# A change to a kernel

A Trainium2 kernel in raw Bass. Each change is traced through the code before it is run; then its result is given, and at the end why.

## The inputs

From the reference program:

~~~python
kernel_name = 'mk_gnn_resnorm_d1_gnn_r64_321fbf'
_drawn_inputs = setup_inputs
def setup_inputs(seed: int=0):
    np.random.seed(seed)
    _w = jnp.asarray
    def _rec_inputs():
        import jax
        import jax.numpy as jnp
        _gk = jax.random.key(seed)
        x = -0.000202 + 1 * jax.random.normal(jax.random.fold_in(_gk, 1), (100000, 256), jnp.float32)
        src = jax.random.randint(jax.random.fold_in(_gk, 2), (25000,), 0, 100000, jnp.int32)
        dst = jnp.minimum((100000 * jax.random.uniform(jax.random.fold_in(_gk, 3), (25000,)) ** 2.0).astype(jnp.int32), 99999)
        _o = jnp.argsort(dst, stable=True)
        src = src[_o]
        dst = dst[_o]
        return (x, src, dst)
    x, src, dst = _rec_inputs()
    def _L0_gnn_setup():
        import jax, jax.numpy as jnp
        import numpy as np
        N_NODES = 25000
        N_EDGES = 6250
        D = 256
        key = jax.random.key(seed)
        k1, k2, k3, k4, k5 = jax.random.split(key, 5)
        feat = jax.random.normal(k1, (N_NODES, D), dtype=jnp.float32)
        src = jax.random.randint(k2, (N_EDGES,), 0, N_NODES, dtype=jnp.int32)
        dst = jax.random.randint(k3, (N_EDGES,), 0, N_NODES, dtype=jnp.int32)
        a = float(np.sqrt(6.0 / (D + D)))
        W1 = jax.random.uniform(k4, (D, D), minval=-a, maxval=a, dtype=jnp.float32)
        W2 = jax.random.uniform(k5, (D, D), minval=-a, maxval=a, dtype=jnp.float32)
        b = jnp.zeros((D,), dtype=jnp.float32)
        return {'feat': feat, 'W1': W1, 'W2': W2, 'b': b, 'src': src, 'dst': dst}
    _L0_gnn_all = _L0_gnn_setup()
    _L0_gnn_in = {k: v for k, v in _L0_gnn_all.items() if k in ('W1', 'W2', 'b')}
    del _L0_gnn_all
    return {'x': x, 'src': src, 'dst': dst, 'L0_gnn_W1': _L0_gnn_in['W1'], 'L0_gnn_W2': _L0_gnn_in['W2'], 'L0_gnn_b': _L0_gnn_in['b']}
def setup_inputs(seed=0):
    import zlib
    import numpy as np
    out = dict(_drawn_inputs(seed))
    spreads = {'L0_gnn_b': (0.0, 0.1)}
    factors = {}
    for name, (base, spread) in spreads.items():
        noise = np.random.default_rng([zlib.crc32(name.encode()), seed]).standard_normal(out[name].shape)
        drawn = base * np.exp(spread * noise) if base else spread * noise
        out[name] = jnp.asarray(drawn.astype(out[name].dtype))
    for name, factor in factors.items():
        out[name] = (out[name] * factor).astype(out[name].dtype)
    return out
~~~

## The kernel

This version passes the check below.

~~~python
def gnn_resnorm(nc, x, src, dst, w1, w2, b, out):
    from contextlib import ExitStack
    import concourse.bass as bass
    from concourse import mybir
    F32, F16, I32 = mybir.dt.float32, mybir.dt.float16, mybir.dt.int32
    ALU = mybir.AluOpType
    ACT = mybir.ActivationFunctionType
    P = 128
    N, D = x.shape
    E = src.shape[0]
    KB = D // P
    TILES = -(-E // P)
    TOP = P
    REST = TILES - TOP
    E_LAST = E - (TILES - 1) * P
    HI = -(-N // P)
    HH = HI // 2
    TABLE = P * HI
    PAD_SRC = TABLE - 1
    PAD_DST = 150000
    SKIP = 1 << 18
    LN_EPS = 1e-5
    SLOPE = 0.01
    R = 8
    ROWS = P * R
    CHUNKS = N // ROWS
    LEFT = N - CHUNKS * ROWS
    RL = 7
    PL = LEFT // RL
    STEPS = CHUNKS + 1
    NX = 6
    D0 = 2
    DPASSES = (CHUNKS - D0) // NX
    D1 = D0 + DPASSES * NX
    LK = TILES // STEPS
    assert HI == 2 * HH and PL * RL == LEFT and LK * STEPS == TILES
    ER = 8
    EPASSES = TILES // ER - 1
    E0 = 4
    E1 = E0 + ER * EPASSES
    G0 = ER
    G1 = G0 + ER * EPASSES
    AHEAD = 4
    SCATTER_LAG = 8
    x_chunks = x[0:CHUNKS * ROWS, :].rearrange("(c p r) d -> c p (r d)", p=P, r=R)
    o_chunks = out[0:CHUNKS * ROWS, :].rearrange("(c p r) d -> c p (r d)", p=P, r=R)
    x_left = x[CHUNKS * ROWS:N, :].rearrange("(p r) d -> p (r d)", r=RL)
    o_left = out[CHUNKS * ROWS:N, :].rearrange("(p r) d -> p (r d)", r=RL)
    table = nc.dram_tensor("degree_root_table", (TABLE, 1), F32).ap()
    keys = nc.dram_tensor("edge_keys", (1 + TILES * P,), F32).ap()
    ctx = ExitStack()
    with ctx:
        def sb(name, shape, dt=F32):
            return ctx.enter_context(nc.sbuf_tensor(name, shape, dt))
        def pb(name, shape, dt=F32):
            return ctx.enter_context(nc.psum_tensor(name, shape, dt))
        def sem(name):
            return ctx.enter_context(nc.semaphore(name))
        def sems(name, n):
            return [sem(f"{name}{k}") for k in range(n)]
        ident = sb("ident", [P, P])
        iota_i = sb("iota_i", [P, HI], I32)
        iota_h = sb("iota_h", [P, HI], F16)
        w_sb = sb("w_sb", [P, 2, KB, D])
        brow = sb("brow", [1, D])
        ones = sb("ones", [1, P])
        eps = sb("eps", [P, 1])
        minus1 = sb("minus1", [1, 1])
        cst = sb("cst", [P, 1, D])
        bb = sb("bb", [P, D])
        cjunk = sb("cjunk", [P, D])
        cn = sb("cn", [P, 4])
        rows_i = sb("rows_i", [P, 3, 2, P], I32)
        rows_f = sb("rows_f", [P, 3, 2, P])
        cols = sb("cols", [P, 3, TILES])
        cols_i = sb("cols_i", [P, 2, TILES], I32)
        hilo_i = sb("hilo_i", [P, 2, 2, TILES], I32)
        hilo = sb("hilo", [P, 2, 2, TILES])
        tix_f = sb("tix_f", [P, TILES, 2])
        tix = sb("tix", [P, TILES, 2], I32)
        same = sb("same", [P, TILES])
        rix_f = sb("rix_f", [P, TILES, 2])
        rix = sb("rix", [P, TILES, 2], I32)
        weight = sb("weight", [P, TILES])
        oh_lo = sb("oh_lo", [P, 2, P], F16)
        oh_hi = sb("oh_hi", [P, 2, HI], F16)
        root = sb("root", [P, HI])
        xy = sb("xy", [P, NX, R, D])
        bst = sb("bst", [P, 2, R, 6])
        mv = sb("mv", [P, NX, R, 2])
        std = sb("std", [P, NX, R])
        rstd = sb("rstd", [P, NX, R])
        nmr = sb("nmr", [P, NX, R])
        lk_ix = sb("lk_ix", [P, 2, LK, 2], I32)
        lk_v = sb("lk_v", [P, 2, LK, 2])
        lk_p = sb("lk_p", [P, LK])
        xs = sb("xs", [P, ER, D])
        xd = sb("xd", [P, ER, D])
        gix = sb("gix", [P, ER, 2], I32)
        six = sb("six", [P, 4, 1], I32)
        kr = sb("kr", [P, 4, 1 + P])
        match = sb("match", [P, 2, P])
        goes_on = sb("goes_on", [P, 2, P])
        tsum = sb("tsum", [P, 2, KB, P])
        ab = sb("ab", [P, 2, 2, KB, P])
        z = sb("z", [P, 4, D])
        lr = sb("lr", [P, 4, D])
        sq = sb("sq", [P, 2, D])
        ss = sb("ss", [P, 4, 2])
        nr = sb("nr", [P, 4, 2])
        y = sb("y", [P, 4, D])
        est = sb("est", [P, 4, 6])
        emv = sb("emv", [P, 4, 2])
        esd = sb("esd", [P, 4, 2])
        eo = sb("eo", [P, 4, D])
        hist = [pb(f"hist{k}", [P, 512]) for k in range(2)]
        ps_t = [pb(f"ps_t{k}", [P, 512]) for k in range(2)]
        ps_x = [pb(f"ps_x{k}", [P, 512]) for k in range(2)]
        ps_e = [pb(f"ps_e{k}", [P, 512]) for k in range(2)]
        s_zero = sem("s_zero")
        s_ident = sem("s_ident")
        s_iota = sem("s_iota")
        s_go = sem("s_go")
        s_rows = sem("s_rows")
        s_bias = sem("s_bias")
        s_w = sem("s_w")
        s_setup = sem("s_setup")
        s_rows_f = sem("s_rows_f")
        s_keys = sem("s_keys")
        s_cols = sem("s_cols")
        s_cols_read = sem("s_cols_read")
        s_csq = sem("s_csq")
        s_cready = sem("s_cready")
        s_onehot = sem("s_onehot")
        s_hist = sem("s_hist")
        s_clip = sem("s_clip")
        s_root = sem("s_root")
        s_table = sem("s_table")
        s_load = sems("s_load", NX)
        s_store = sems("s_store", NX)
        s_added = sem("s_added")
        s_bst = sem("s_bst")
        s_var = sem("s_var")
        s_std = sem("s_std")
        s_recip = sem("s_recip")
        s_rstd = sem("s_rstd")
        s_normed = sem("s_normed")
        s_lkix = sem("s_lkix")
        s_lk = sems("s_lk", 2)
        s_lkp = sem("s_lkp")
        s_weight = sem("s_weight")
        s_gix = sem("s_gix")
        s_rowsin = sems("s_rowsin", ER)
        s_kr = sems("s_kr", 4)
        s_match = sem("s_match")
        s_tt = sem("s_tt")
        s_xt = sem("s_xt")
        s_tsum = sem("s_tsum")
        s_ab = sem("s_ab")
        s_emb = sem("s_emb")
        s_z = sem("s_z")
        s_leaky = sem("s_leaky")
        s_sq = sem("s_sq")
        s_norm = sem("s_norm")
        s_clamp = sem("s_clamp")
        s_unit = sem("s_unit")
        s_y = sem("s_y")
        s_est = sem("s_est")
        s_evar = sem("s_evar")
        s_esd = sem("s_esd")
        s_ers = sem("s_ers")
        s_eo = sem("s_eo")
        s_scat = sems("s_scat", 4)
        block = ctx.enter_context(nc.Block())
        def lap(n, k, i, off):
            return (n // k) * i + off // k
        def parts(c):
            return (PL, RL) if isinstance(c, int) and c == CHUNKS else (P, R)
        @block.sync
        def _(sp):
            def load(i, off):
                c, slot = NX * i + off, off % NX
                pc, rc = parts(c)
                if off >= NX or not isinstance(i, int):
                    sp.wait_ge(s_store[slot], 16 * lap(NX, NX, i, off))
                sp.dma_start(xy[0:pc, slot, 0:rc, :].rearrange("p r d -> p (r d)"),
                             x_left if pc == PL else x_chunks[c]).then_inc(s_load[slot], 16)
            def store(i, off):
                c, slot = NX * i + off, off % NX
                pc, rc = parts(c)
                sp.wait_ge(s_normed, c + 1)
                sp.dma_start(o_left if pc == PL else o_chunks[c],
                             xy[0:pc, slot, 0:rc, :].rearrange("p r d -> p (r d)")).then_inc(s_store[slot], 16)
            def load_keys(i, off):
                t = ER * i + off
                if off >= 4 or not isinstance(i, int):
                    sp.wait_ge(s_match, t - 3)
                sp.dma_start(kr[:, off % 4, :],
                             keys[bass.ds(t * P, 1 + P)].rearrange("(o e) -> o e", o=1).to_broadcast([P, 1 + P])
                             ).then_inc(s_kr[off % 4], 16)
            sp.wait_ge(s_zero, 1)
            for k, (vec, first) in enumerate(((src, 0), (dst, 0), (dst, 1))):
                full = (TILES - 1) * P
                sp.dma_start(rows_i[:, k, 0, :], vec[first:first + TOP * P].rearrange("(t e) -> t e", e=P)).then_inc(s_rows, 16)
                sp.dma_start(rows_i[0:REST - 1, k, 1, :],
                             vec[first + TOP * P:first + full].rearrange("(t e) -> t e", e=P)).then_inc(s_rows, 16)
                sp.dma_start(rows_i[REST - 1:REST, k, 1, 0:E_LAST - first],
                             vec[first + full:E].rearrange("(o e) -> o e", o=1)).then_inc(s_rows, 16)
            sp.dma_start(bb[:, :], b.rearrange("(o d) -> o d", o=1).to_broadcast([P, D])).then_inc(s_bias, 16)
            for c in range(3):
                load(0, c)
            sp.dma_start(brow[:, :], b.rearrange("(o d) -> o d", o=1)).then_inc(s_w, 16)
            sp.dma_start(w_sb[:, 0, :, :], w1.rearrange("(k p) n -> p k n", p=P)).then_inc(s_w, 16)
            sp.dma_start(w_sb[:, 1, :, :], w2.rearrange("(k p) n -> p k n", p=P)).then_inc(s_w, 16)
            sp.wait_ge(s_rows_f, 1)
            sp.dma_start(keys[0:1].rearrange("(o e) -> o e", o=1), minus1[:, :]).then_inc(s_keys, 16)
            sp.dma_start(keys[1:1 + TOP * P].rearrange("(t e) -> t e", e=P), rows_f[:, 1, 0, :]).then_inc(s_keys, 16)
            sp.dma_start(keys[1 + TOP * P:1 + TILES * P].rearrange("(t e) -> t e", e=P),
                         rows_f[0:REST, 1, 1, :]).then_inc(s_keys, 16)
            sp.wait_ge(s_root, 1)
            sp.dma_start(table.rearrange("(l h) o -> l (h o)", h=HI), root[:, :]).then_inc(s_table, 16)
            for c in range(D0):
                load(0, c + 3)
                if c >= 1:
                    store(0, c - 1)
            with sp.Fori(0, DPASSES) as i:
                for u in range(NX):
                    load(i, D0 + u + 3)
                    store(i, D0 + u - 1)
            for c in range(D1, STEPS + 1):
                if c + 3 < STEPS:
                    load(0, c + 3)
                store(0, c - 1)
            sp.wait_ge(s_keys, 48)
            for t in range(E0):
                load_keys(0, t)
            with sp.Fori(0, EPASSES) as i:
                for u in range(ER):
                    load_keys(i, E0 + u)
            for t in range(E1, TILES):
                load_keys(0, t)
        @block.gpsimd
        def _(pool):
            nc.gpsimd.memset(rows_i[:, 0, :, :], PAD_SRC)
            nc.gpsimd.memset(rows_i[:, 1, :, :], PAD_DST)
            nc.gpsimd.memset(rows_i[:, 2, :, :], PAD_DST + 1)
            nc.gpsimd.memset(minus1[:, :], -1.0)
            nc.gpsimd.memset(ones[:, :], 1.0)
            nc.gpsimd.memset(eps[:, :], LN_EPS)
            nc.gpsimd.memset(ident[:, :], 0.0).then_inc(s_zero, 1)
            pool.wait_ge(s_zero, 1)
            nc.gpsimd.affine_select(out=ident[:, :], in_=ident[:, :], compare_op=ALU.not_equal, fill=1.0,
                                    base=0, pattern=[[-1, P]], channel_multiplier=1).then_inc(s_ident, 1)
            nc.gpsimd.iota(iota_i[:, :], pattern=[[1, HI]], base=0, channel_multiplier=0).then_inc(s_iota, 1)
            nc.gpsimd.memset(lk_v[:, :, :, :], 1.0)
            nc.gpsimd.memset(xs[:, :, :], 0.0)
            nc.gpsimd.memset(xd[:, :, :], 0.0).then_inc(s_zero, 1)
            def look_up(i, off):
                c, slot = NX * i + off, off % 2
                pool.wait_ge(s_lkix, c + 1)
                pool.sem_inc(s_go)
                for j in range(LK):
                    for k in range(2):
                        nc.gpsimd.indirect_dma_start(
                            lk_v[:, slot, j, k:k + 1], None, table,
                            bass.IndirectOffsetOnAxis(ap=lk_ix[:, slot, j, k:k + 1], axis=0),
                            bounds_check=last_entry, oob_is_err=False).then_inc(s_lk[slot], 16)
            last_entry = pool.to_reg(TABLE - 1)
            last_row = pool.to_reg(N - 1)
            pool.wait_ge(s_zero, 2)
            pool.wait_ge(s_table, 16)
            for c in range(D0):
                look_up(0, c)
            with pool.Fori(0, DPASSES) as i:
                for u in range(NX):
                    look_up(i, D0 + u)
            for c in range(D1, STEPS):
                look_up(0, c)
            def gather(i, off):
                t, slot = ER * i + off, off % ER
                pool.wait_ge(s_gix, t + 1)
                if off >= ER or not isinstance(i, int):
                    pool.wait_ge(s_y, t - ER + 1)
                    pool.wait_ge(s_tt, t - ER + 1)
                pool.sem_inc(s_go)
                for k, buf in enumerate((xs, xd)):
                    nc.gpsimd.indirect_dma_start(
                        buf[:, slot, :], None, x,
                        bass.IndirectOffsetOnAxis(ap=gix[:, slot, k:k + 1], axis=0),
                        bounds_check=last_row, oob_is_err=False).then_inc(s_rowsin[slot], 16)
            def scatter(i, off):
                t, slot = ER * i + off, off % 4
                pool.wait_ge(s_eo, t + 1)
                pool.sem_inc(s_go)
                nc.gpsimd.indirect_dma_start(
                    out, bass.IndirectOffsetOnAxis(ap=six[:, slot, 0:1], axis=0), eo[:, slot, :], None,
                    bounds_check=last_row, oob_is_err=False).then_inc(s_scat[slot], 16)
            for t in range(SCATTER_LAG):
                gather(0, t)
            for slot in range(NX):
                pool.wait_ge(s_store[slot], 16 * (-(-(STEPS - slot) // NX)))
            for t in range(SCATTER_LAG, G0):
                gather(0, t)
                scatter(0, t - SCATTER_LAG)
            with pool.Fori(0, EPASSES) as i:
                for u in range(ER):
                    gather(i, G0 + u)
                    scatter(i, G0 + u - SCATTER_LAG)
            for t in range(G1, TILES + SCATTER_LAG):
                if t < TILES:
                    gather(0, t)
                scatter(0, t - SCATTER_LAG)
            for slot in range(4):
                pool.wait_ge(s_scat[slot], 16 * (TILES // 4))
        @block.scalar
        def _(act):
            act.wait_ge(s_setup, 1)
            nc.scalar.activation(cjunk[:, :], cst[:, 0, :], ACT.Square, accum_out=cn[:, 0:1]).then_inc(s_csq, 1)
            act.wait_ge(s_csq, 1)
            nc.scalar.activation(cn[:, 1:2], cn[:, 0:1], ACT.Sqrt).then_inc(s_csq, 1)
            act.wait_ge(s_clip, 1)
            nc.scalar.activation(root[:, :], root[:, :], ACT.Sqrt).then_inc(s_root, 1)
            def dense_std(i, off):
                c, slot = NX * i + off, off % NX
                pc, rc = parts(c)
                act.wait_ge(s_var, c + 1)
                nc.scalar.activation(std[0:pc, slot, 0:rc], mv[0:pc, slot, 0:rc, 1], ACT.Sqrt,
                                     bias=eps[0:pc, :]).then_inc(s_std, 1)
            def dense_norm(i, off):
                c, slot = NX * i + off, off % NX
                pc, rc = parts(c)
                act.wait_ge(s_rstd, c + 1)
                for r in range(rc):
                    last = nc.scalar.activation(xy[0:pc, slot, r, :], xy[0:pc, slot, r, :], ACT.Identity,
                                                scale=rstd[0:pc, slot, r:r + 1], bias=nmr[0:pc, slot, r:r + 1])
                last.then_inc(s_normed, 1)
            dense_std(0, 0)
            for c in range(1, D0):
                dense_std(0, c)
                dense_norm(0, c - 1)
            with act.Fori(0, DPASSES) as i:
                for u in range(NX):
                    dense_std(i, D0 + u)
                    dense_norm(i, D0 + u - 1)
            for c in range(D1, STEPS):
                dense_std(0, c)
                dense_norm(0, c - 1)
            dense_norm(0, STEPS - 1)
            def take_product(i, off):
                t, slot = ER * i + off, off % 4
                act.wait_ge(s_emb, t + 1)
                if off >= 4 or not isinstance(i, int):
                    act.wait_ge(s_leaky, t - 3)
                nc.scalar.activation(z[:, slot, :], ps_e[off % 2][:, 0:D], ACT.Identity).then_inc(s_z, 1)
            def row_norm(i, off):
                t, slot = ER * i + off, off % 4
                act.wait_ge(s_leaky, t + 1)
                nc.scalar.activation(sq[:, off % 2, :], lr[:, slot, :], ACT.Square,
                                     accum_out=ss[:, slot, 0:1]).then_inc(s_sq, 1)
                act.wait_ge(s_sq, t + 1)
                nc.scalar.activation(ss[:, slot, 1:2], ss[:, slot, 0:1], ACT.Sqrt).then_inc(s_norm, 1)
            def edge_std(i, off):
                t, slot = ER * i + off, off % 4
                act.wait_ge(s_evar, t + 1)
                nc.scalar.activation(esd[:, slot, 0:1], emv[:, slot, 1:2], ACT.Sqrt,
                                     bias=eps[:, :]).then_inc(s_esd, 1)
            def edge_step(i, off, t):
                if t is None or t < TILES:
                    take_product(i, off)
                if t is None or 1 <= t < TILES + 1:
                    row_norm(i, off - 1)
                if t is None or t >= 2:
                    edge_std(i, off - 2)
            for t in range(E0):
                edge_step(0, t, t)
            with act.Fori(0, EPASSES) as i:
                for u in range(ER):
                    edge_step(i, E0 + u, None)
            for t in range(E1, TILES + 2):
                edge_step(0, t, t)
        @block.vector
        def _(dve):
            done = [0]
            def setup(ins):
                done[0] += 1
                ins.then_inc(s_setup, 1)
                dve.wait_ge(s_setup, done[0])
            dve.wait_ge(s_bias, 16)
            setup(nc.vector.scalar_tensor_tensor(out=cst[:, 0, :], in0=bb[:, :], scalar=SLOPE, in1=bb[:, :],
                                                 op0=ALU.mult, op1=ALU.max))
            dve.wait_ge(s_rows, 144)
            nc.vector.tensor_copy(rows_f[:, :, :, :], rows_i[:, :, :, :]).then_inc(s_rows_f, 1)
            dve.wait_ge(s_iota, 1)
            setup(nc.vector.tensor_copy(iota_h[:, :], iota_i[:, :]))
            dve.wait_ge(s_cols, 6)
            setup(nc.vector.tensor_copy(cols[:, 0:2, :].rearrange("p k t -> p (k t)"), ps_t[0][:, 0:2 * TILES]))
            setup(nc.vector.tensor_copy(cols[:, 2, :], ps_t[1][:, 0:TILES]))
            setup(nc.vector.tensor_copy(cols_i[:, :, :], cols[:, 0:2, :]))
            setup(nc.vector.tensor_scalar(hilo_i[:, 0, :, :], cols_i[:, :, :], P - 1, None, ALU.bitwise_and))
            setup(nc.vector.tensor_scalar(hilo_i[:, 1, :, :], cols_i[:, :, :], 7, None, ALU.logical_shift_right))
            setup(nc.vector.tensor_copy(hilo[:, :, :, :], hilo_i[:, :, :, :]))
            def one_hots(i, off):
                t, slot = 2 * i + off, off % 2
                if off >= 2 or not isinstance(i, int):
                    dve.wait_ge(s_hist, t - 1)
                nc.vector.tensor_scalar(oh_lo[:, slot, :], iota_h[:, 0:P], hilo[:, 0, 0, bass.ds(t, 1)], None,
                                        ALU.is_equal)
                nc.vector.tensor_scalar(oh_hi[:, slot, :], iota_h[:, :], hilo[:, 1, 0, bass.ds(t, 1)], None,
                                        ALU.is_equal).then_inc(s_onehot, 1)
            for t in range(2):
                one_hots(0, t)
            with dve.Fori(0, (TILES - 4) // 2) as i:
                for u in range(2):
                    one_hots(i, 2 + u)
            for t in range(TILES - 2, TILES):
                one_hots(0, t)
            for k in range(2):
                setup(nc.vector.scalar_tensor_tensor(out=tix_f[:, :, k], in0=hilo[:, 0, k, :], scalar=float(HI),
                                                     in1=hilo[:, 1, k, :], op0=ALU.mult, op1=ALU.add))
            setup(nc.vector.tensor_copy(tix[:, :, :], tix_f[:, :, :]))
            setup(nc.vector.tensor_tensor(same[:, :], cols[:, 1, :], cols[:, 2, :], ALU.is_equal))
            setup(nc.vector.tensor_copy(rix_f[:, :, 0], cols[:, 0, :]))
            setup(nc.vector.scalar_tensor_tensor(out=rix_f[:, :, 1], in0=same[:, :], scalar=float(SKIP),
                                                 in1=cols[:, 1, :], op0=ALU.mult, op1=ALU.add))
            setup(nc.vector.tensor_copy(rix[:, :, :], rix_f[:, :, :]))
            dve.wait_ge(s_csq, 2)
            setup(nc.vector.tensor_scalar(cn[:, 2:3], cn[:, 1:2], 1e-12, None, ALU.max))
            setup(nc.vector.reciprocal(cn[:, 3:4], cn[:, 2:3]))
            setup(nc.vector.tensor_scalar(cst[:, 0, :], cst[:, 0, :], cn[:, 3:4], None, ALU.mult))
            dve.wait_ge(s_hist, TILES)
            nc.vector.tensor_scalar(root[:, 0:HH], hist[0][:, 0:HH], 1.0, None, ALU.max)
            nc.vector.tensor_scalar(root[:, HH:HI], hist[1][:, 0:HH], 1.0, None, ALU.max).then_inc(s_clip, 1)
            def edge_weight(i, off):
                c, slot = NX * i + off, off % 2
                dve.wait_ge(s_lk[slot], 32 * LK * (lap(NX, 2, i, off) + 1))
                nc.vector.tensor_tensor(lk_p[:, :], lk_v[:, slot, :, 0], lk_v[:, slot, :, 1], ALU.mult).then_inc(s_lkp, 1)
                dve.wait_ge(s_lkp, c + 1)
                nc.vector.reciprocal(weight[:, bass.ds(c * LK, LK)], lk_p[:, :]).then_inc(s_weight, 1)
            def look_up_indices(i, off):
                c, slot = NX * i + off, off % 2
                nc.vector.tensor_copy(lk_ix[:, slot, :, :], tix[:, bass.ds(c * LK, LK), :]).then_inc(s_lkix, 1)
            def dense_stats(i, off):
                c, slot = NX * i + off, off % NX
                pc, rc = parts(c)
                dve.wait_ge(s_load[slot], 16 * (lap(NX, NX, i, off) + 1))
                nc.vector.tensor_tensor(xy[0:pc, slot, 0:rc, :], xy[0:pc, slot, 0:rc, :],
                                        cst[0:pc, :, :].to_broadcast([pc, rc, D]), ALU.add).then_inc(s_added, 1)
                dve.wait_ge(s_added, c + 1)
                for r in range(rc):
                    last = nc.vector.bn_stats(bst[0:pc, off % 2, r, :], xy[0:pc, slot, r, :])
                last.then_inc(s_bst, 1)
                dve.wait_ge(s_bst, c + 1)
                look_up_indices(i, off)
                for r in range(rc):
                    last = nc.vector.bn_aggr(mv[0:pc, slot, r, :], bst[0:pc, off % 2, r, :])
                last.then_inc(s_var, 1)
            def dense_rstd(i, off):
                c, slot = NX * i + off, off % NX
                pc, rc = parts(c)
                dve.wait_ge(s_std, c + 1)
                nc.vector.reciprocal(rstd[0:pc, slot, 0:rc], std[0:pc, slot, 0:rc]).then_inc(s_recip, 1)
                dve.wait_ge(s_recip, c + 1)
                nc.vector.scalar_tensor_tensor(out=nmr[0:pc, slot, 0:rc], in0=mv[0:pc, slot, 0:rc, 0], scalar=-1.0,
                                               in1=rstd[0:pc, slot, 0:rc], op0=ALU.mult, op1=ALU.mult).then_inc(s_rstd, 1)
            for c in range(D0):
                dense_stats(0, c)
                if c >= 1:
                    dense_rstd(0, c - 1)
            with dve.Fori(0, DPASSES) as i:
                for u in range(NX):
                    edge_weight(i, D0 + u - 2)
                    dense_stats(i, D0 + u)
                    dense_rstd(i, D0 + u - 1)
            for c in range(D1, STEPS + 2):
                edge_weight(0, c - 2)
                if c < STEPS:
                    dense_stats(0, c)
                if c <= STEPS:
                    dense_rstd(0, c - 1)
            def row_indices(i, off):
                t, slot = ER * i + off, off % ER
                nc.vector.tensor_copy(gix[:, slot, :], rix[:, bass.ds(t, 1), :].rearrange("p o k -> p (o k)")).then_inc(s_gix, 1)
            def match_keys(i, off):
                t, slot = ER * i + off, off % 2
                dve.wait_ge(s_kr[off % 4], 16 * (lap(ER, 4, i, off) + 1))
                if off >= 2 or not isinstance(i, int):
                    dve.wait_ge(s_tt, t - 1)
                nc.vector.tensor_scalar(match[:, slot, :], kr[:, off % 4, 1:1 + P], cols[:, 1, bass.ds(t, 1)],
                                        weight[:, bass.ds(t, 1)], ALU.is_equal, ALU.mult)
                nc.vector.tensor_scalar(goes_on[:, slot, :], kr[:, off % 4, 1:1 + P], kr[:, off % 4, 0:1], None,
                                        ALU.is_equal).then_inc(s_match, 1)
            def combine(i, off):
                t, slot = ER * i + off, off % 2
                dve.wait_ge(s_match, t + 1)
                dve.wait_ge(s_tt, t + 1)
                if off >= 1 or not isinstance(i, int):
                    dve.wait_ge(s_tsum, t)
                for k in range(KB):
                    last = nc.vector.scalar_tensor_tensor(
                        out=tsum[:, slot, k, :], in0=goes_on[:, slot, :], scalar=tsum[:, 1 - slot, k, P - 1:P],
                        in1=ps_t[slot][:, k * P:(k + 1) * P], op0=ALU.mult, op1=ALU.add)
                last.then_inc(s_tsum, 1)
                dve.wait_ge(s_tsum, t + 1)
                dve.wait_ge(s_xt, t + 1)
                if off >= 2 or not isinstance(i, int):
                    dve.wait_ge(s_emb, t - 1)
                xt = ps_x[slot][:, 0:D].rearrange("p (k e) -> p k e", k=KB)
                nc.vector.tensor_tensor(ab[:, slot, 0, :, :], tsum[:, slot, :, :], xt, ALU.add)
                nc.vector.tensor_tensor(ab[:, slot, 1, :, :], tsum[:, slot, :, :], xt, ALU.mult).then_inc(s_ab, 1)
            def leaky(i, off):
                t, slot = ER * i + off, off % 4
                dve.wait_ge(s_z, t + 1)
                nc.vector.scalar_tensor_tensor(out=lr[:, slot, :], in0=z[:, slot, :], scalar=SLOPE,
                                               in1=z[:, slot, :], op0=ALU.mult, op1=ALU.max).then_inc(s_leaky, 1)
            def residual(i, off, then_indices):
                t, slot = ER * i + off, off % 4
                dve.wait_ge(s_norm, t + 1)
                nc.vector.tensor_scalar(nr[:, slot, 0:1], ss[:, slot, 1:2], 1e-12, None, ALU.max).then_inc(s_clamp, 1)
                dve.wait_ge(s_clamp, t + 1)
                nc.vector.reciprocal(nr[:, slot, 1:2], nr[:, slot, 0:1]).then_inc(s_unit, 1)
                dve.wait_ge(s_unit, t + 1)
                nc.vector.scalar_tensor_tensor(out=y[:, slot, :], in0=lr[:, slot, :], scalar=nr[:, slot, 1:2],
                                               in1=xd[:, off % ER, :], op0=ALU.mult, op1=ALU.add).then_inc(s_y, 1)
                dve.wait_ge(s_y, t + 1)
                nc.vector.bn_stats(est[:, slot, :], y[:, slot, :]).then_inc(s_est, 1)
                dve.wait_ge(s_est, t + 1)
                if then_indices:
                    row_indices(i, off + 3 + AHEAD)
                nc.vector.bn_aggr(emv[:, slot, :], est[:, slot, :]).then_inc(s_evar, 1)
            def finish(i, off):
                t, slot = ER * i + off, off % 4
                dve.wait_ge(s_esd, t + 1)
                nc.vector.reciprocal(esd[:, slot, 1:2], esd[:, slot, 0:1]).then_inc(s_ers, 1)
                dve.wait_ge(s_ers, t + 1)
                if off >= 4 or not isinstance(i, int):
                    dve.wait_ge(s_scat[slot], 16 * lap(ER, 4, i, off))
                nc.vector.tensor_copy(six[:, slot, :], rix[:, bass.ds(t, 1), 1:2].rearrange("p o k -> p (o k)"))
                nc.vector.tensor_scalar(eo[:, slot, :], y[:, slot, :], emv[:, slot, 0:1], esd[:, slot, 1:2],
                                        ALU.subtract, ALU.mult).then_inc(s_eo, 1)
            nc.vector.memset(tsum[:, 1, :, :], 0.0).then_inc(s_setup, 1)
            dve.wait_ge(s_setup, done[0] + 1)
            dve.wait_ge(s_weight, STEPS)
            for t in range(AHEAD):
                row_indices(0, t)
            match_keys(0, 0)
            def edge_step(i, off, t):
                more = t is None or t + AHEAD < TILES
                if t is not None and t < 3:
                    row_indices(i, off + AHEAD)
                if t is None or t + 1 < TILES:
                    match_keys(i, off + 1)
                if t is None or t < TILES:
                    combine(i, off)
                if t is None or 2 <= t < TILES + 2:
                    leaky(i, off - 2)
                if t is None or 3 <= t < TILES + 3:
                    residual(i, off - 3, more)
                if t is None or t >= 4:
                    finish(i, off - 4)
            for t in range(E0):
                edge_step(0, t, t)
            with dve.Fori(0, EPASSES) as i:
                for u in range(ER):
                    edge_step(i, E0 + u, None)
            for t in range(E1, TILES + 4):
                edge_step(0, t, t)
        @block.tensor
        def _(pe):
            pe.wait_ge(s_rows_f, 1)
            pe.wait_ge(s_ident, 1)
            for k in range(3):
                bank, at = (ps_t[0], k * TILES) if k < 2 else (ps_t[1], 0)
                nc.tensor.transpose(bank[:, at:at + TOP], rows_f[:, k, 0, :], ident[:, :]).then_inc(s_cols, 1)
                nc.tensor.transpose(bank[:, at + TOP:at + TILES], rows_f[0:REST, k, 1, :],
                                    ident[0:REST, 0:REST]).then_inc(s_cols, 1)
            def count_sources(i, off, first=False, last=False):
                t, slot = 2 * i + off, off % 2
                pe.wait_ge(s_onehot, t + 1)
                for k in range(2):
                    ins = nc.tensor.matmul(hist[k][:, 0:HH], oh_lo[:, slot, :], oh_hi[:, slot, k * HH:(k + 1) * HH],
                                           start=first, stop=last)
                ins.then_inc(s_hist, 1)
            for t in range(2):
                count_sources(0, t, first=(t == 0))
            with pe.Fori(0, (TILES - 4) // 2) as i:
                for u in range(2):
                    count_sources(i, 2 + u)
            for t in range(TILES - 2, TILES):
                count_sources(0, t, last=(t == TILES - 1))
            def sum_edges(i, off):
                t, slot = ER * i + off, off % 2
                pe.wait_ge(s_rowsin[off % ER], 32 * (lap(ER, ER, i, off) + 1))
                pe.wait_ge(s_match, t + 1)
                if off >= 2 or not isinstance(i, int):
                    pe.wait_ge(s_tsum, t - 1)
                for k in range(KB):
                    last = nc.tensor.matmul(ps_t[slot][:, k * P:(k + 1) * P], xs[:, off % ER, k * P:(k + 1) * P],
                                            match[:, slot, :], start=True, stop=True)
                last.then_inc(s_tt, 1)
                if off >= 2 or not isinstance(i, int):
                    pe.wait_ge(s_ab, t - 1)
                for k in range(KB):
                    last = nc.tensor.transpose(ps_x[slot][:, k * P:(k + 1) * P], xd[:, off % ER, k * P:(k + 1) * P],
                                               ident[:, :])
                last.then_inc(s_xt, 1)
            def embed(i, off):
                t, slot = ER * i + off, off % 2
                pe.wait_ge(s_ab, t + 1)
                if off >= 2 or not isinstance(i, int):
                    pe.wait_ge(s_z, t - 1)
                for m in range(2):
                    for k in range(KB):
                        nc.tensor.matmul(ps_e[slot][:, 0:D], ab[:, slot, m, k, :], w_sb[:, m, k, :],
                                         start=(m == 0 and k == 0), stop=False)
                nc.tensor.matmul(ps_e[slot][:, 0:D], ones[:, :], brow[:, :], start=False, stop=True).then_inc(s_emb, 1)
            pe.wait_ge(s_w, 48)
            pe.wait_ge(s_zero, 2)
            for t in range(E0):
                sum_edges(0, t)
                if t >= 1:
                    embed(0, t - 1)
            with pe.Fori(0, EPASSES) as i:
                for u in range(ER):
                    sum_edges(i, E0 + u)
                    embed(i, E0 + u - 1)
            for t in range(E1, TILES + 1):
                if t < TILES:
                    sum_edges(0, t)
                embed(0, t - 1)
_INS = ['x', 'src', 'dst', 'L0_gnn_W1', 'L0_gnn_W2', 'L0_gnn_b']
_OUTS = [((100000, 256), 'float32')]
def kernel(**inputs):
    import numpy as _np
    import concourse.bacc as _bacc
    from concourse import mybir as _mybir
    from concourse.bass_utils import run_bass_kernel_spmd as _run
    nc = _bacc.Bacc("TRN2", target_bir_lowering=False, num_devices=1)
    arrays, args = {}, []
    for name in _INS:
        a = _np.ascontiguousarray(inputs[name])
        arrays[f"in_{name}_dram"] = a
        args.append(nc.dram_tensor(f"in_{name}_dram", a.shape, _mybir.dt.from_np(a.dtype), kind="ExternalInput").ap())
    for i, (shape, dtype) in enumerate(_OUTS):
        dt = _mybir.dt.from_np(_np.dtype(dtype))
        args.append(nc.dram_tensor(f"out_{i}_dram", shape, dt, kind="ExternalOutput").ap())
    gnn_resnorm(nc, *args)
    r = _run(nc, [arrays], core_ids=[0])
    got = tuple(r.results[0][f"out_{i}_dram"] for i in range(len(_OUTS)))
    return got[0]
~~~

## The check

Each version is built for the chip and then run in the instruction-level simulator with its race detector on. The run must end, and the outputs must be finite and agree with the reference within bounds. A version can fail by a data race, a semaphore race, a deadlock, NaN or inf, wrong values, a read of memory that it has not written, or a refusal by the build. The simulator fills memory that was never written with NaN and refuses most reads of bytes that still belong to an earlier tile.

## Change 1, to the kernel above

~~~diff
--- before.py
+++ after.py
@@ -29,7 +29,7 @@
     PL = LEFT // RL
     STEPS = CHUNKS + 1
     NX = 6
-    D0 = 2
+    D0 = 3
     DPASSES = (CHUNKS - D0) // NX
     D1 = D0 + DPASSES * NX
     LK = TILES // STEPS
@@ -557,12 +557,12 @@
                     residual(i, off - 3, more)
                 if t is None or t >= 4:
                     finish(i, off - 4)
-            for t in range(E0):
+            for t in range(G0):
                 edge_step(0, t, t)
             with dve.Fori(0, EPASSES) as i:
                 for u in range(ER):
-                    edge_step(i, E0 + u, None)
-            for t in range(E1, TILES + 4):
+                    edge_step(i, G0 + u, None)
+            for t in range(G1, TILES + 4):
                 edge_step(0, t, t)
         @block.tensor
         def _(pe):
~~~

### Trace

1. Hunk 1: `D0` goes from 2 to 3. `D0`, `DPASSES` and `D1` drive the dense loops of sync, gpsimd, scalar and vector; among those touched are `xy`, `bst`, `lk_ix`, `lk_v`, `lk_p`, `weight` and `s_load`, `s_store`, `s_lkix`, `s_lk`, `s_lkp`, `s_weight`. Hunk 2: the vector edge loop's prologue, body and tail go from `E0`/`E1` to `G0`/`G1`; touched are the edge buffers and their semaphores.

2. Constants. TILES = 196, HI = 782, CHUNKS = 97, LEFT = 672, PL = 96, STEPS = 98, LK = 2. Old: DPASSES = 95//6 = 15, D1 = 92. New: 94//6 = 15, D1 = 93. EPASSES = 23, E1 = 188, G0 = 8, G1 = 192.

3. Sync queue. The prologue loads chunks 3, 4, 5 into unused slots. Loop: `load(i, D0 + u + 3)` has off 6..11 and waits `s_store[slot]` for 16*(i+1), which is c//6 earlier stores. The step handling c has issued stores up to c-2 before loading c+3, whose slot needs store c-3. The last loop step is 92, loading 95; the tail loads 96 and the 96-partition chunk 97. Closed by the wait in `load`.

4. Scalar queue. The prologue does std 0..2 and norm 0..1, the loop std 3..92 and norm 2..91, the tail std 93..97 and norms 92..97. Each chunk occurs once, so `s_std` and `s_normed` stay aligned with `c + 1`.

5. Gpsimd look-ups. Prologue 0..2, loop off 3..8, tail 93..97. Slot off % 2 stays c % 2, since 6 is even. Every chunk is looked up once.

6. Vector dense part: does each chunk still get its `edge_weight`? The prologue is `for c in range(D0): dense_stats(0, c)` plus `if c >= 1: dense_rstd(0, c - 1)`; it contains no `edge_weight`. With D0 = 2, the loop's first call `edge_weight(i, D0 + u - 2)` had off 0. With D0 = 3 it has off 1. Loop: chunks 1..90; tail `edge_weight(0, c - 2)`: 91..97. Chunk 0 is never called, so there are 97 calls against STEPS = 98.

7. First loop trip, i = 0, u = 0, c = 1, slot 1. `dve.wait_ge(s_lk[slot], 32 * LK * (lap(NX, 2, i, off) + 1))` asks 64*(0+1) = 64; chunk 1's four gathers of 16 give that. Then `nc.vector.tensor_tensor(lk_p...)...then_inc(s_lkp, 1)` raises `s_lkp` from 0 to 1. Next `dve.wait_ge(s_lkp, c + 1)` asks for 2. The only increment of `s_lkp` is in `edge_weight`, on this same queue, after this wait. Vector stops for ever.

8. Consequences: later `dense_stats` never issue, so `s_var`, `s_lkix`, `s_normed` stall, and scalar, gpsimd and sync stop behind them. Even past it, `s_weight` would reach only 97 against `dve.wait_ge(s_weight, STEPS)`.

9. Was the skipped call also guarding a buffer? Prologue `dense_stats(0, 2)` calls `look_up_indices`, which writes `lk_ix[:, 0]` again. Chunk 0's gathers read those indices, and the removed wait on `s_lk[0]` for 64 was what ordered them. Vector's remaining waits there (`s_load`, `s_added`, `s_bst`, `s_std`, `s_recip`) carry nothing of gpsimd's gathers. Likewise the gathers of chunks 0 and 2 both write `lk_v` slot 0, and the Trainium skill's DMA page says two DMAs through one engine are not ordered. So unordered accesses exist before the hang. Whether they are caught depends on the detector and timing: chunk 2's indices come two dense steps after chunk 0's.

10. Hunk 2. Prologue t = 0..7, loop off 8..15 over 23 trips covers t = 8..191, tail 192..199. `match_keys` in the loop reaches 192; `row_indices` at off + 4 reaches 195. `finish` at off 4 and above waits `s_scat[slot]` for 16*(2i + off//4), right for t//4 earlier scatters. Order and slots equal the old sequence; four trips moved from loop to prologue and the same four counts from tail to loop. No fault here.

11. Ranking. The `s_lkp` wait for 2 with a count of 1 cannot be met on any schedule. The unordered reuse of `lk_ix` and `lk_v` slot 0 comes earlier in program order and is the rival reading, but depends on how it is detected. The forecast is a hang in the vector queue at the first dense loop trip.

Verdict before the run: it deadlocks (chance of passing: 2 in 100).

### Result

The version failed with a data race.

~~~text
RaceCondition: Single-core race (core 0)
WRITE(lk_ix) without proper synchronization with prior op READ(lk_ix) that updates s_lk0 to 16, but this WRITE only waited on s_lk0 >= 0.
Prior Instruction I-320 :  PL DMACopy out=[dt.float32@lk_v_set:[[8, 128], [1, 1]]] in=[dt.float32@degree_root_table_set:[[1, 100096], [1, 1]], dt.int32@lk_ix_set:[[8, 128], [1, 1]], R[Pool_val_100095_312]] queue=qPoolDynamic mode=Copy oob_is_err=False cce_op=AluOpType.bypass single_packet=False ant_dge_precooked=False  update:S[s_lk0]+=16
Current Instruction I-1187 : DVE TensorCopy wait:S[s_bst]>=3 out=[dt.int32@lk_ix_set:[[8, 128], [1, 4]]] in=[dt.int32@tix_set+8:[[392, 128], [1, 4]]]  update:S[s_lkix]++1
~~~

## Trying a fix

Step 9 found it: I-1187 is chunk 2's index copy into `lk_ix` slot 0, I-320 a gather of chunk 0, and `s_lk0 >= 0` the missing wait for 64. The `edge_weight` call that step 6 misses must stand before `dense_stats(0, 2)`; that also cures step 7's hang.

~~~diff
--- before.py
+++ after.py
@@ -464,4 +464,6 @@
                                                in1=rstd[0:pc, slot, 0:rc], op0=ALU.mult, op1=ALU.mult).then_inc(s_rstd, 1)
             for c in range(D0):
+                if c >= 2:
+                    edge_weight(0, c - 2)
                 dense_stats(0, c)
                 if c >= 1:
~~~

Vector now waits for `s_lk[0]` at 64 and reads `lk_v` slot 0 before chunk 2's indices raise `s_lkix` to 3, so both reuses are ordered. Calls cover chunk 0, then 1 to 90, then 91 to 97: 98 in all, so `s_lkp` and `s_weight` match their waits. The remaining risk is the shifted edge loop, which the first fault hid; its offsets, slots and counts keep the old sequence, so a pass is expected. Chance of passing: 95 in 100.

The patched version passed the check.

The run confirms that the race on `lk_ix` is gone and that the run ends with outputs in bounds, so the 98 `edge_weight` calls meet the counts waited on; the patched version was not run on a chip. The patch cures the fault: it gives chunk 0 the wait it had before the change, and gives up neither hunk. The edge-loop hunk passed only together with the first, so it is not proven alone.

## Why change 1 failed

The rule, from the code and the message: a write over indices that a DMA reads must be ordered after that DMA's completion, here by a wait for its full completion count, on the write's own queue or on one that it follows through a semaphore. At `D0 = 2` the loop's first `edge_weight(i, D0 + u - 2)` was chunk 0's, ahead of `dense_stats` of chunk 2. A second rule decides the hang: a wait cannot pass when its missing increment stands behind it on the same queue.

The chip would be harmed too: the `s_lkp` wait hangs by the code (not run). Whether the indices would be overwritten in time to misdirect a gather depends on timing (not run).

The trace in hindsight. Step 11 went wrong. It had both faults before it, but ranked the `s_lkp` hang first because the race "depends on how it is detected". The last sentence of step 9 had assumed the same when it let the catch depend on "the detector and timing". The message shows the detector judging by the semaphore values waited on, not by a collision in time.

The code shows the order: `dense_stats(0, 2)` stands in the prologue, and the hanging `dve.wait_ge(s_lkp, c + 1)` only in the first loop trip. Nothing before the prologue write can block for ever, so the unordered write is reached on every schedule, ahead of the hang.

The arithmetic of steps 6 and 7 holds for the failing version. The "four trips" of step 10 are four steps, t = 4 to 7; the edge loop keeps its 23 trips.

To carry over. When a prologue of a software pipeline is lengthened, check that each later-stage call the loop made for those iterations moved with it, since its wait may guard a buffer that is used again. An unordered write that issues before a certain hang, when the access it conflicts with issues before the hang too, is met first by a detector that judges by semaphore waits.
